# A change to a kernel

A Trainium2 kernel in raw Bass. Each change is traced through the code before it is run; then its result is given, and at the end why.

## The inputs

From the reference program:

~~~python
kernel_name = 'mk_gnn_resnorm_d1_gnn_r8_0c3a28'
_drawn_inputs = setup_inputs
def setup_inputs(seed: int=0):
    np.random.seed(seed)
    _w = jnp.asarray
    def _rec_inputs():
        import jax
        import jax.numpy as jnp
        _gk = jax.random.key(seed)
        x = -0.000202 + 1 * jax.random.normal(jax.random.fold_in(_gk, 1), (12500, 128), jnp.float32)
        src = jax.random.randint(jax.random.fold_in(_gk, 2), (200000,), 0, 12500, jnp.int32)
        dst = jnp.minimum((12500 * jax.random.uniform(jax.random.fold_in(_gk, 3), (200000,)) ** 2.0).astype(jnp.int32), 99999)
        _o = jnp.argsort(dst, stable=True)
        src = src[_o]
        dst = dst[_o]
        edge_attr_128 = 7.68618e-05 + 1.00005 * jax.random.normal(jax.random.fold_in(_gk, 11), (200000, 128), jnp.float32)
        return (x, src, dst, edge_attr_128)
    x, src, dst, edge_attr_128 = _rec_inputs()
    def _L0_gnn_setup():
        import jax, jax.numpy as jnp
        import numpy as np
        HIDDEN = 128
        HEADS = 8
        HEAD_DIM = HIDDEN // HEADS
        N_NODES = 6250
        N_EDGES = 62500
        key = jax.random.key(seed)
        ks = jax.random.split(key, 12)
        s = 1.0 / np.sqrt(HIDDEN)
        inp = {'edge_state': jax.random.normal(ks[0], (N_NODES, HIDDEN), jnp.float32), 'lg_edge_index': jax.random.randint(ks[1], (2, N_EDGES), 0, N_NODES, jnp.int64), 'angle_emb': jax.random.normal(ks[2], (N_EDGES, HIDDEN), jnp.float32), 'Wq': jax.random.normal(ks[3], (HIDDEN, HIDDEN), jnp.float32) * s, 'bq': jnp.zeros((HIDDEN,), jnp.float32), 'Wk': jax.random.normal(ks[4], (HIDDEN, HIDDEN), jnp.float32) * s, 'bk': jnp.zeros((HIDDEN,), jnp.float32), 'Wv': jax.random.normal(ks[5], (HIDDEN, HIDDEN), jnp.float32) * s, 'bv': jnp.zeros((HIDDEN,), jnp.float32), 'We': jax.random.normal(ks[6], (HIDDEN, HIDDEN), jnp.float32) * s, 'Wskip': jax.random.normal(ks[7], (HIDDEN, HIDDEN), jnp.float32) * s, 'bskip': jnp.zeros((HIDDEN,), jnp.float32), 'Wbeta': jax.random.normal(ks[8], (3 * HIDDEN, 1), jnp.float32) * s, 'ln_gamma': jnp.ones((HIDDEN,), jnp.float32), 'ln_beta': jnp.zeros((HIDDEN,), jnp.float32)}
        return inp
    _L0_gnn_all = _L0_gnn_setup()
    _L0_gnn_in = {k: v for k, v in _L0_gnn_all.items() if k in ('Wq', 'bq', 'Wk', 'bk', 'Wv', 'bv', 'We', 'Wskip', 'bskip', 'Wbeta', 'ln_gamma', 'ln_beta')}
    del _L0_gnn_all
    return {'x': x, 'src': src, 'dst': dst, 'edge_attr_128': edge_attr_128, 'L0_gnn_Wq': _L0_gnn_in['Wq'], 'L0_gnn_bq': _L0_gnn_in['bq'], 'L0_gnn_Wk': _L0_gnn_in['Wk'], 'L0_gnn_bk': _L0_gnn_in['bk'], 'L0_gnn_Wv': _L0_gnn_in['Wv'], 'L0_gnn_bv': _L0_gnn_in['bv'], 'L0_gnn_We': _L0_gnn_in['We'], 'L0_gnn_Wskip': _L0_gnn_in['Wskip'], 'L0_gnn_bskip': _L0_gnn_in['bskip'], 'L0_gnn_Wbeta': _L0_gnn_in['Wbeta'], 'L0_gnn_ln_gamma': _L0_gnn_in['ln_gamma'], 'L0_gnn_ln_beta': _L0_gnn_in['ln_beta']}
def setup_inputs(seed=0):
    import zlib
    import numpy as np
    out = dict(_drawn_inputs(seed))
    spreads = {'L0_gnn_bq': (0.0, 0.386),
     'L0_gnn_bk': (0.0, 0.8),
     'L0_gnn_bv': (0.0, 0.1),
     'L0_gnn_bskip': (0.0, 0.1),
     'L0_gnn_ln_gamma': (1.0, 0.2),
     'L0_gnn_ln_beta': (0.0, 0.1)}
    factors = {}
    for name, (base, spread) in spreads.items():
        noise = np.random.default_rng([zlib.crc32(name.encode()), seed]).standard_normal(out[name].shape)
        drawn = base * np.exp(spread * noise) if base else spread * noise
        out[name] = jnp.asarray(drawn.astype(out[name].dtype))
    for name, factor in factors.items():
        out[name] = (out[name] * factor).astype(out[name].dtype)
    return out
~~~

## The kernel

This version passes the check below. Parts that the changes do not touch are left out, as marked.

~~~python
import math
from contextlib import ExitStack
import concourse.bass as bass
from concourse import mybir
F32 = mybir.dt.float32
BF16 = mybir.dt.bfloat16
I32 = mybir.dt.int32
ALU = mybir.AluOpType
ACT = mybir.ActivationFunctionType
AX_X = mybir.AxisListType.X
RMAX = bass.bass_isa.ReduceOp.max
P = 128
H = 8
D = 16
C = H * D
N_NODES = 12500
N_EDGES = 200000
TILES_G = 4
EDGES_G = TILES_G * P
TILES_Q = 2 * TILES_G
PAIRS = 2 * -(-N_EDGES // (4 * EDGES_G))
# ... lines 22 to 27 stand in the diff
AC = C + H
PAIR = TILES_Q * P
FP = PAIRS // 2
FK = GROUPS // FP
LAG = 4
KEPT = 112
EPS = 1e-5
RANGE = 60.0
BIG = 1e30
TB = 3
TSLOTS = 4
TAB_ROUNDS = BLOCKS // TB
Q_ROUNDS = 4
ROUND = 4
KVQ_DMAS = 6
W_DMAS = 6
ZERO_DMAS = 11
ZERO_W = BLOCKS * AC // ZERO_DMAS
UNITS = OUT_BLOCKS // 2
ALL_UNITS = UNITS + 2
UW = 2 * P
CG = C + 1
STAGES = ("xr", "seen", "gate", "keep", "mix", "inv1", "off1", "unit", "turn", "bend", "back", "rows", "spread", "inv2",
          "off2", "norm", "out")
DELTAS = (0, 1, 0, 1, 0, 1, 0, 1, 1, 1, 0, 1, 0, 1, 0, 1, 1)
Q_UNITS = -(-ROWS // UW)
Q_AHEAD = 6
STEPS = PAIRS + 20
def plan():
    at, ready = {}, []
    p0 = 0
    for u in range(ALL_UNITS):
        if u < UNITS:
            done = PAIRS * math.sqrt(min(1.0, (u + 1) * UW / N_NODES))
# ... lines 62 to 68 stand in the diff
        for stage, delta in zip(STAGES, DELTAS):
            step += delta
            if stage == "out" and step + 2 <= PAIRS:
# ... lines 72 to 78 stand in the diff
    build = dict(zip(free, range(Q_AHEAD, Q_UNITS)))
    for q in range(PAIRS):
        rows = UW * max([Q_AHEAD] + [u + 1 for t, u in build.items() if t + 5 <= q])
        assert rows >= min(N_NODES + P, KEPT * (2 * q + 2) + P)
    return build
def build(nc, xT, x, eaT, srcT, dstT, dst, edgeT, w, out):
    ctx = ExitStack()
    with ctx:
        def sb(name, shape, dt=F32):
            return ctx.enter_context(nc.sbuf_tensor(name, shape, dt))
        def ps(name, shape):
            return ctx.enter_context(nc.psum_tensor(name, shape, F32))
        def sem(name):
            return ctx.enter_context(nc.semaphore(name))
        kv_tab = nc.dram_tensor("kv_tab", (ROWS, 2 * C), F32).ap()
        q_tab = nc.dram_tensor("q_tab", (ROWS, C), F32).ap()
        sum_tab = nc.dram_tensor("sum_tab", (ROWS, AC), F32).ap()
        first_tab = nc.dram_tensor("first_tab", (GROUPS, AC), F32).ap()
        max_tab = nc.dram_tensor("max_tab", (ROWS, H), F32).ap()
        rel_row = nc.dram_tensor("rel_row", (1, EDGES), BF16).ap()
        e_ps = [ps(f"e_ps{u}", [P, 512]) for u in range(2)]
        q_ps = [ps(f"q_ps{u}", [P, 512]) for u in range(2)]
        sum_ps = [ps(f"sum_ps{u}", [P, 512]) for u in range(2)]
        max_ps = ps("max_ps", [P, 512])
        neg_ps = max_ps[:, 256:257]
        wt_ps = ps("wt_ps", [P, 512])
        row_id = wt_ps[:, 256:257]
        wt = wt_ps[:, 0:2 * TILES_Q * H].rearrange("p (a t h) -> p a t h", a=4, t=TILES_G)
# ... lines 107 to 130 left out
        first = sb("first", [1, GROUPS])
        first_b = sb("first_b", [P, GROUPS])
# ... lines 133 to 139 left out
        kv = sb("kv", [P, 4, TILES_G, 2 * C])
# ... lines 141 to 145 left out
        dist_en = sb("dist_en", [P, 2, TILES_G, P], BF16)
        hot_en = sb("hot_en", [P, 4, TILES_G, P])
        kve = sb("kve", [P, 4, TILES_G, 2, C])
# ... lines 149 to 155 left out
        wv = sb("wv", [P, 4, TILES_G, AC])
        sums = sb("sums", [P, 4, AC])
# ... lines 158 to 168 left out
        alike = sb("alike", [FP, FK, GROUPS])
        lower = sb("lower", [FP, FK, GROUPS])
# ... lines 171 to 187 left out
        g_old = sums[:, 0, :]
        g_new = sums[:, 1, :]
# ... lines 190 to 211 left out
        u_sum = part(4, 2, AC)
# ... lines 213 to 229 left out
        assert carve[0] <= TILES * H
# ... lines 231 to 275 left out
        kv_ld = [sem(f"kv_ld{s}") for s in range(4)]
# ... lines 277 to 288 left out
        sums_ok = sem("sums_ok")
# ... lines 290 to 311 left out
        sums_st = sem("sums_st")
        rows_ld = [sem(f"rows_ld{p}") for p in range(2)]
# ... lines 314 to 357 left out
        g_ld = sem("g_ld")
        g_idx_ok = sem("g_idx_ok")
        g_get = [sem(f"g_get{k}") for k in range(4)]
        g_go = sem("g_go")
        g_pe = sem("g_pe")
        g_dve = sem("g_dve")
        g_act = sem("g_act")
        store_free = sem("store_free")
        wskip_ok = sem("wskip_ok")
        stats_in = sem("stats_in")
        block = ctx.enter_context(nc.Block())
        kv_rows = kv_tab.rearrange("(r p b) c -> p r (b c)", p=P, b=TB)
        ahead_rows = q_tab[0:Q_AHEAD * UW, :].rearrange("(r p b) c -> p r (b c)", p=P, b=TB)
        sum_rows = sum_tab.rearrange("(b p) c -> p b c", p=P)
        out_rows = out.rearrange("(b p) c -> p b c", p=P)
        dst_line = dst.rearrange("(one e) -> one e", one=1)
        later_rows = sum_tab[1:ROWS, :]
        sum_zero = sum_tab.rearrange("(p j) c -> p (j c)", p=P)
        rounds = PAIRS // ROUND
        tab_banks = [e_ps[0], e_ps[1], q_ps[0], q_ps[1], sum_ps[0], sum_ps[1]]
        G_OWN, G_EXP, G_WV, G_DVE = 4, 18, 20, 23
        H_DVE, H_ACT, H_PE = 14, 10, 3
        at, ready = plan()
        build = query_plan()
        SPOT_STEP = [t for t, us in at["xr"].items() if UNITS in us][0]
        def kve_head(q):
            return 3 * q + 1
        def head_rows(q):
# ... lines 386 to 391 stand in the diff
            return P if u < UNITS else FP
        def q_blocks(r):
            return min(2, BLOCKS - 2 * r)
        def q_rows(r):
            b = q_blocks(r)
            return q_tab[r * UW:r * UW + b * P, :].rearrange("(p b) c -> p b c", b=b)
        def unit_sums(u):
            return u_sum[:, u % 4, :, :] if u < UNITS else base[:, 2 * (u - UNITS):2 * (u - UNITS) + 2, :]
        xr_to = sum_ps[0][:, AC:AC + 2 * CG].rearrange("p (k c) -> p k c", k=2)
        turn_to = sum_ps[1][:, AC:AC + UW].rearrange("p (k c) -> p k c", k=2)
        spot_to = e_ps[0][:, 0:FK * FP].rearrange("p (k c) -> p k c", k=FK)
        late_to = e_ps[1][:, 0:UW].rearrange("p (k c) -> p k c", k=2)
        back_step = {u: t for t, us in at["back"].items() for u in us}
        def back_to(u):
            return late_to if back_step[u] >= PAIRS + 2 else turn_to
        @block.sync
        def _(sp):
            for k, name in enumerate(("Wk", "Wv", "Wq")):
                sp.dma_start(w_kvq[:, k * C:(k + 1) * C], w[name]).then_inc(kvq_ld, 16)
            for k, name in enumerate(("bk", "bv", "bq")):
                sp.dma_start(b_kvq[:, k * C:(k + 1) * C], w[name].partition_broadcast(P)).then_inc(kvq_ld, 16)
            def table_load(r):
                sp.dma_start(xt_buf[:, r % TSLOTS, :], xT[:, r * (TB * P):(r + 1) * (TB * P)]).then_inc(xt_ld[r % TSLOTS], 16)
            def table_store(r):
                sp.wait_ge(tab_ev, (r + 1) * TB)
                sp.dma_start(kv_rows[:, r:r + 1, :], tab_buf[:, r % TSLOTS, :, :].rearrange("p b c -> p (b c)").unsqueeze(1)
                             ).then_inc(tab_st[r % TSLOTS], 16)
            for r in range(TSLOTS):
# ... lines 420 to 452 left out
            def window(g):
                return sp.value_load(dst_all[0:1, g * TILES_G:g * TILES_G + 1], min_val=0, max_val=N_NODES)
            def load_edges(q):
                if q >= 2:
                    sp.wait_ge(e_ok, 2 * q - 2)
                sp.dma_start(ea[:, q % 2, :], eaT[:, q * PAIR:(q + 1) * PAIR]).then_inc(ea_ld[q % 2], 16)
            def load_row(q):
                if q >= 2:
                    sp.wait_ge(hotne_ok, 2 * q - 2)
                sp.dma_start(row_b[:, q % 2, :], rel_row[:, q * PAIR:(q + 1) * PAIR].to_broadcast([P, PAIR])
                             ).then_inc(row_ld[q % 2], 16)
            def load_queries(q):
                nodes = [window(2 * q + u) for u in range(2)]
                if q >= 2:
                    sp.wait_ge(q_ok, 2 * q - 2)
                    sp.sem_inc(store_free, 1)
                for u in range(2):
                    sp.dma_start(q_win[:, 2 * (q % 2) + u, :], q_tab[bass.ds(nodes[u], P), :]
                                 ).then_inc(qw_ld[q % 2], 16)
            def store(g):
                w0 = window(g)
                if g:
                    sp.wait_ge(sums_st, 16 * g)
                else:
                    sp.wait_ge(zero_st, 32)
                sp.sem_inc(store_free, 1)
                sp.wait_ge(sums_ok, g + 1)
# ... lines 480 to 485 stand in the diff
                for p in range(2):
# ... lines 487 to 493 stand in the diff
                    sp.wait_ge(back_mm, u - 7)
# ... lines 495 to 503 stand in the diff
            load_edges(0)
            sp.wait_ge(rel_st, 16)
            load_row(0)
            load_edges(1)
            load_row(1)
            sp.wait_ge(zeros_ok, 1)
            for row in (0, ROWS - P):
                sp.dma_start(sum_tab[row:row + P, :], zeros[:, 0:AC]).then_inc(zero_st, 16)
            sp.wait_ge(ahead_st, 16 * Q_ROUNDS)
            sp.wait_ge(flag_ok, 1)
            grouped = sp.value_load(flag[0:1, 0:1], min_val=0, max_val=1)
            with sp.If(grouped):
                for q in range(2):
                    load_queries(q)
# ... lines 518 to 523 stand in the diff
                    if 4 <= q < PAIRS + 4:
                        store(2 * q - 8)
                    if q - 5 in build:
                        queries_landed(build[q - 5])
                    if q < PAIRS:
                        load_queries(q)
                    if q - 4 in build:
                        store_queries(build[q - 4])
                    if q > 2 and q + 1 in build:
                        load_nodes(build[q + 1])
# ... lines 534 to 547 stand in the diff
                    sp.wait_ge(rows_out[p], 16 * ((UNITS + 3 - p) // 4))
                sp.wait_ge(spot_out, 16 * FK)
            with sp.Else():
                for r in range(Q_AHEAD, Q_UNITS):
                    load_nodes(r)
                    if r >= Q_AHEAD + 2:
                        store_queries(r - 2)
                for r in range(Q_UNITS - 2, Q_UNITS):
                    store_queries(r)
                for r in range(Q_UNITS - 4, Q_UNITS):
                    queries_landed(r)
                for p in range(2):
                    sp.wait_ge(ea_ld[p], 16)
                    sp.wait_ge(row_ld[p], 16)
                sp.wait_ge(zero_st, 32)
            sp.wait_ge(wide_ok, 1)
            general = sp.value_load(wide[0:1, 0:1], min_val=0, max_val=1)
            with sp.If(general):
                for k in range(ZERO_DMAS):
                    sp.dma_start(sum_zero[:, k * ZERO_W:(k + 1) * ZERO_W], zeros[:, :]).then_inc(g_init, 16)
                sp.wait_ge(g_low_ok, 1)
                sp.dma_start(max_tab.rearrange("(p j) h -> p (j h)", p=P), g_low).then_inc(g_init, 16)
                def tile_load(t):
                    sp.dma_start(g_ea, eaT[:, bass.ds(t * P, P)]).then_inc(g_ld, 16)
                    sp.dma_start(g_dst, dst_line[:, bass.ds(t * P, P)].to_broadcast([P, P])).then_inc(g_ld, 16)
                tile_load(0)
                with sp.Fori(1, TILES) as t:
                    for k in range(2):
# ... lines 576 to 586 left out
                    sp.wait_ge(h_st, 16 * b + 16)
                    sp.sem_inc(store_free, 1)
        @block.gpsimd
        def _(pool):
            pool.memset(zeros[:, :], 0.0).then_inc(zeros_ok, 1)
            pool.iota(iota_pn[:, :], [[-1, P]], base=0, channel_multiplier=1,
                      allow_small_or_imprecise_dtypes=True).then_inc(iota_ok, 1)
            pool.iota(iota_n[:, :], [[1, P]], base=0, channel_multiplier=0,
                      allow_small_or_imprecise_dtypes=True).then_inc(iota_ok, 1)
            pool.iota(part_id[:, :], [[0, 1]], base=0, channel_multiplier=1,
                      allow_small_or_imprecise_dtypes=True).then_inc(iota_ok, 1)
            pool.iota(pair_id[:, :], [[1, PAIRS]], base=0, channel_multiplier=-2,
                      allow_small_or_imprecise_dtypes=True).then_inc(iota_ok, 1)
            pool.wait_ge(setup, 9)
            pool.partition_all_reduce(bad_all[:, :], bad[:, 3:4], P, RMAX).then_inc(bad_ok, 1)
            pool.wait_ge(flag_ok, 1)
            grouped = pool.value_load(flag[0:1, 0:1], min_val=0, max_val=1)
            for r in range(TSLOTS):
                pool.wait_ge(tab_st[r], 16 * len(range(r, TAB_ROUNDS, TSLOTS)))
            def gather(q):
                par = q % 2
                for u in range(2):
                    s = 2 * par + u
                    for t in range(TILES_G):
                        if q >= 2 and u == 0 and t == 0:
                            pool.wait_ge(q_ok, 2 * (q - 2) + 2)
                            if q >= 3:
                                pool.wait_ge(kve_ok, kve_head(q - 3))
# ... lines 615 to 620 stand in the diff
                        ).then_inc(head_ld[q % 3] if u == t == 0 else kv_ld[s], 16)
            with pool.If(grouped):
                pool.wait_ge(ix_ld, 16)
                for q in range(PAIRS):
                    gather(q)
                pool.wait_ge(kve_ok, kve_count(GROUPS - 3))
                for k in range(FK):
                    pool.indirect_dma_start(
# ... lines 629 to 635 stand in the diff
                        in_offset=bass.IndirectOffsetOnAxis(ap=edge_i[:, 0, k:k + 1], axis=0),
                    ).then_inc(base_ld, 16)
            pool.wait_ge(wide_steps, 2)
            pool.partition_all_reduce(spread[:, 2:4], spread[:, 0:2], P, RMAX).then_inc(spread_ok, 1)
            with pool.If(grouped):
                pool.wait_ge(put_ok, 1)
                for p in range(4):
                    pool.wait_ge(rows_out[p], 16 * ((UNITS + 3 - p) // 4))
                for k in range(FK):
                    u = UNITS + k // 2
                    if k % 2 == 0:
                        pool.wait_ge(norm_ok, u + 1)
                    pool.indirect_dma_start(
                        out=out[:, :], out_offset=bass.IndirectOffsetOnAxis(ap=put_i[:, k:k + 1], axis=0),
                        in_=u_row[0:FP, u % 4, k % 2, :], in_offset=None, bounds_check=OUT_BLOCKS * P - 1, oob_is_err=False,
                    ).then_inc(spot_out, 16)
            pool.wait_ge(wide_ok, 1)
            general = pool.value_load(wide[0:1, 0:1], min_val=0, max_val=1)
            with pool.If(general):
                def tile_rows(t):
                    pool.sem_inc(g_go, 1)
                    pool.tensor_copy(g_idx[:, 0:1], src_all[:, bass.ds(t, 1)]).then_inc(g_idx_ok, 1)
                    pool.tensor_copy(g_idx[:, 1:2], dst_all[:, bass.ds(t, 1)]).then_inc(g_idx_ok, 1)
                    pool.wait_ge(g_idx_ok, 2 * t + 2)
                    pool.sem_inc(g_go, 1)
                    for k, (to, table, col) in enumerate(((g_kv, kv_tab, 0), (g_q, q_tab, 1), (g_old, sum_tab, 1),
                                                          (g_old_max[:, :], max_tab, 1))):
                        pool.indirect_dma_start(
# ... lines 664 to 684 left out
        def _(pe):
# ... lines 686 to 697 left out
            pe.matmul(max_ps[:, 0:GROUPS], ones_f[:, :], first[:, :], start=True, stop=True).then_inc(first_mm, 1)
# ... lines 699 to 707 left out
            def edge_part(q, par, u, i, first_use):
# ... lines 709 to 711 left out
                if not first_use:
                    pe.wait_ge(kve_ok, kve_count(g - 2))
                for t in range(TILES_G):
                    mm = pe.matmul(e_ps[u][:, t * P:(t + 1) * P],
                                   ea[:, par, (u * TILES_G + t) * P:(u * TILES_G + t + 1) * P], we[:, :],
                                   start=True, stop=True)
                mm.then_inc(e_ok, 1)
            def q_spread(q, par, u, i, first_use):
# ... lines 720 to 723 left out
                if not first_use:
                    pe.wait_ge(prod_ok, g - 1)
                for t in range(TILES_G):
# ... lines 727 to 742 left out
            seen = {"xr": 0, "turn": 0, "back": 0, "query": 0}
# ... lines 744 to 751 left out
            def project(u, t):
                m = height(u)
                if u < UNITS:
                    pe.wait_ge(rows_ld[u % 2], 32 * (u // 2 + 1))
                else:
                    pe.wait_ge(spot_ev, u - UNITS + 1)
                pe.wait_ge(sums_ok, min(2 * t - 3, GROUPS))
# ... lines 759 to 764 left out
                seen["xr"] = u + 1
            def turn_free(t):
                pe.wait_ge(sums_ok, min(2 * t - 2, GROUPS))
# ... lines 768 to 779 left out
            def turn_back(u, t):
# ... lines 781 to 783 left out
                if back_step[u] >= PAIRS + 2:
                    pe.wait_ge(kve_ok, kve_count(GROUPS - 1))
# ... lines 786 to 791 left out
            def node_sums(q, par, u, first_use=False):
                g = 2 * q + u
                s = 2 * par + u
                if u == 0:
                    if seen["xr"]:
                        pe.wait_ge(xr_ev, seen["xr"])
                    if seen["query"]:
                        pe.wait_ge(qrow_ev, seen["query"])
                    for n in due("xr", q + 1):
                        project(n, q + 1)
                    if q + 1 in build:
                        if q:
                            pe.wait_ge(sums_ok, 2 * q - 1)
                        make_queries(build[q + 1])
                else:
                    if seen["turn"]:
                        pe.wait_ge(bend_ok, seen["turn"])
                    if seen["back"]:
                        pe.wait_ge(row_ev, seen["back"])
                    for n in due("turn", q + 1):
                        turn(n, q + 1)
                    for n in due("back", q + 1):
                        turn_back(n, q + 1)
                pe.wait_ge(hoten_ok, g + 1)
                pe.wait_ge(denom_ok, q + 1)
                pe.wait_ge(wv_ok, g + 1)
                if not first_use:
                    pe.wait_ge(sums_ok, g - 1)
                for t in range(TILES_G):
                    mm = pe.matmul(sum_ps[u][:, 0:AC], hot_en[:, s, t, :], wv[:, s, t, :], start=(t == 0),
# ... lines 822 to 833 stand in the diff
                if spread:
                    max_spread(q - LAG + 1, 1 - par, q - 1, q - LAG + 1)
                if top:
                    top_row(q - 1, 1 - par, min(max(q - LAG + 2, 1), PAIRS - LAG))
            with pe.If(grouped):
                for u in range(2):
                    edge_part(0, 0, u, 0, True)
                for u in range(2):
                    q_spread(0, 0, u, 0, True)
                for u in range(2):
                    edge_part(1, 1, u, 0, False)
                top_row(0, 0)
                max_spread(0, 0, 1)
                for u in range(2):
                    q_spread(1, 1, u, 0, False)
                step(1, 1, 0, first_use=True, top=False, spread=False)
                step(2, 0, 1, spread=False)
                step(3, 1, 1, spread=False)
                for i in range(1, rounds - 1):
                    for k in range(ROUND):
                        step(ROUND * i + k, k % 2, (ROUND // 2) * i + k // 2)
                for q in range(PAIRS - ROUND, PAIRS):
                    step(q, q % 2, q // 2, last=q == PAIRS - 1, spread=q - LAG + 1 < PAIRS - LAG)
                for u in range(2):
                    node_sums(PAIRS - 1, 1, u)
                top_row(PAIRS - 1, 1, PAIRS - LAG)
                max_spread(PAIRS - 1, 1, PAIRS, PAIRS - LAG)
                def fix_sums():
                    pe.wait_ge(mask_ok, 2 * FK + 2)
                    pe.wait_ge(prod_ok, GROUPS)
                    pe.wait_ge(firsts_ok, 2)
                    for k in range(FK):
                        for m in range(FK):
                            mm = pe.matmul(q_ps[k // 2][0:FP, (k % 2) * AC:(k % 2 + 1) * AC], alike[:, m, k:GROUPS:FK],
                                           firsts[:, m, :], start=(m == 0), stop=(m == FK - 1))
                        mm.then_inc(fix_mm, 1)
                def spot_turn():
                    pe.wait_ge(spot_ld, 16 * FK)
                    pe.wait_ge(kve_ok, kve_count(GROUPS - 1))
# ... lines 873 to 875 left out
                for t in range(PAIRS + 1, STEPS):
                    for n in due("xr", t):
                        project(n, t)
                    for n in due("turn", t):
                        turn(n, t)
                    for n in due("back", t):
# ... lines 882 to 914 left out
        def _(act):
# ... lines 916 to 921 left out
            def edge_distance(q, u, first_use=False):
                g = 2 * q + u
                if not first_use:
                    act.wait_ge(hoten_ok, g - 1)
                for t in range(TILES_G):
                    last = act.activation(dist_en[:, u, t, :], iota_n[:, :], ACT.Abs,
                                          bias=neg_rel[:, bass.ds(g * TILES_G + t, 1)])
                last.then_inc(disten_ok, 1)
# ... lines 930 to 939 left out
            def weights(q, par, copies, reuse=True):
# ... lines 941 to 944 left out
                act.wait_ge(hotne_ok, min(2 * q + 4, GROUPS))
# ... lines 946 to 952 left out
            def sums_out(q, par, u, i=None):
                g = 2 * q + u
                act.wait_ge(sum_ok, g + 1)
                if i is not None:
                    act.wait_ge(sums_st, 16 * (g - 3))
                    act.wait_ge(rows_st[par], 16 * i)
                act.copy(sums[:, 2 * par + u, :], sum_ps[u][:, 0:AC]).then_inc(sums_ok, 1)
# ... lines 960 to 984 left out
            def gate_exp(u):
# ... lines 986 to 988 left out
                for k in range(2):
                    last = act.activation(u_gate[0:m, 1, u % 8, k:k + 1], u_gate[0:m, 0, u % 8, k:k + 1], ACT.Exp,
                                          scale=-1.0, bias=u_xr[0:m, u % 3, k, C:CG])
                last.then_inc(gexp_ok, 1)
            def keep(u):
                m = height(u)
                act.wait_ge(gate_ready, u + 1)
                for k in range(2):
                    last = act.mul(unit_sums(u)[0:m, k, 0:C], unit_sums(u)[0:m, k, 0:C], u_gate[0:m, 4, u % 8, k:k + 1])
                last.then_inc(keep_ok, 1)
# ... lines 999 to 1007 left out
            def normal(u, which, rows, done):
                m = height(u)
                act.wait_ge(off_ok[which], u + 1)
                for k in range(2):
                    last = act.activation(rows[0:m, k, :], rows[0:m, k, :], ACT.Identity,
                                          bias=u_off[0:m, which, u % 8, k:k + 1], scale=u_inv[0:m, which, u % 8, k:k + 1])
                last.then_inc(done, 1)
            def banks_out(t):
                for u in due("seen", t):
# ... lines 1017 to 1019 left out
                for u in due("bend", t):
                    bend(u)
                for u in due("rows", t):
                    fetch_rows(u)
            def unit_part(t):
                for u in due("seen", t):
                    gate_exp(u)
                for u in due("keep", t):
                    keep(u)
                for u in due("inv1", t):
                    inverse(u, 0)
                for u in due("inv2", t):
                    inverse(u, 1)
                for u in due("unit", t):
                    normal(u, 0, u_mix[:, u % 3, :, :], unit_ok)
                for u in due("norm", t):
                    normal(u, 1, u_row[:, u % 4, :, :], norm_ok)
            def spot_out_of_bank():
                act.wait_ge(spot_mm, 1)
                for v in range(2):
                    u = UNITS + v
# ... lines 1041 to 1059 left out
            with act.If(grouped):
# ... lines 1061 to 1074 left out
                for t in range(PAIRS, STEPS):
# ... lines 1076 to 1119 left out
        def _(dve):
# ... lines 1121 to 1141 left out
            dve.tensor_copy(first[:, :], dst_all[0:1, 0:TILES:TILES_G]).then_inc(setup, 1)
# ... lines 1143 to 1148 left out
            dve.tensor_copy(first_b[:, :], max_ps[:, 0:GROUPS]).then_inc(setup, 1)
# ... lines 1150 to 1156 left out
            rel3 = neg_rel[:, :].rearrange("p (g t) -> p g t", t=TILES_G)
            dve.tensor_tensor(rel3, first_b[:, :].unsqueeze(2).to_broadcast([P, GROUPS, TILES_G]), rel3,
# ... lines 1159 to 1184 left out
                                     ).then_inc(put_ok, 1)
            table_rows(14)
            dve.tensor_reduce(bad[:, 1:2], neg_rel[:, :], AX_X, ALU.min, negate=True).then_inc(low_ok, 1)
            dve.wait_ge(low_ok, 3)
            dve.tensor_scalar(bad[:, 1:2], bad[:, 1:2], float(-KEPT), None, ALU.add).then_inc(setup, 1)
            dve.wait_ge(setup, 8)
            dve.tensor_reduce(bad[:, 3:4], bad[:, 0:3], AX_X, ALU.max).then_inc(setup, 1)
            for r in range(15, TAB_ROUNDS):
                table_rows(r)
            dve.memset(eps_b[:, :], EPS).then_inc(eps_ok, 1)
            dve.wait_ge(w_ld, 16 * W_DMAS)
            dve.tensor_tensor(w_out[:, :], wbeta[:, 0, :], wbeta[:, 2, :], ALU.add).then_inc(gate_ok, 1)
            dve.tensor_tensor(w_skip[:, :], wbeta[:, 2, :], wbeta[:, 1, :], ALU.subtract).then_inc(gate_ok, 1)
            dve.wait_ge(gate_ok, 2)
            dve.tensor_tensor_reduce(skip_junk[:, :], wskip[:, 0:C], w_skip[:, :], 1.0, 0.0, ALU.mult, ALU.add,
                                     wskip[:, C:CG]).then_inc(wskip_ok, 1)
            dve.tensor_copy(skip_row[:, 0:C], bskip[0:1, :])
            dve.wait_ge(wskip_ok, 1)
            dve.tensor_tensor_reduce(skip_junk[0:1, :], bskip[0:1, :], w_skip[0:1, :], 1.0, 0.0, ALU.mult, ALU.add,
                                     skip_row[:, C:CG]).then_inc(wskip_ok, 1)
            dve.tensor_copy(bq_row[:, :], b_kvq[0:1, 2 * C:3 * C]).then_inc(bqrow_ok, 1)
            dve.wait_ge(ident_ok, 1)
            dve.tensor_scalar(ident2, ident[:, :], 2.0, None, ALU.mult).then_inc(ident2_ok, 1)
            dve.wait_ge(bad_ok, 1)
            dve.tensor_scalar(flag[:, :], bad_all[:, :], 0.0, None, ALU.is_le).then_inc(flag_ok, 1)
            dve.wait_ge(flag_ok, 1)
            grouped = dve.value_load(flag[0:1, 0:1], min_val=0, max_val=1)
            def keys_values(q, par, u, i, reuse):
# ... lines 1213 to 1219 stand in the diff
                if reuse:
                    dve.wait_ge(wv_ok, g - 3)
                e4 = e_ps[u][:, :].rearrange("p (t c) -> p t c", c=C).unsqueeze(2)
                if u == 0:
                    dve.tensor_tensor(kve[:, s, 0, :, :], head_rows(q).rearrange("p (a c) -> p a c", a=2),
# ... lines 1225 to 1231 stand in the diff
            def products(q, par, u, first_use):
                g = 2 * q + u
                s = 2 * par + u
                dve.wait_ge(q_ok, g + 1)
                dve.wait_ge(kve_ok, kve_count(g))
                if not (first_use and par == 0):
                    dve.wait_ge(logit_ok, g - 1)
                dve.tensor_tensor(prod[:, u, :].rearrange("p (t c) -> p t c", c=C),
                                  q_ps[u][:, :].rearrange("p (t c) -> p t c", c=C),
                                  kve[:, s, :, 0, :], ALU.mult).then_inc(prod_ok, 1)
            def logits(q, par, u):
                g = 2 * q + u
                dve.wait_ge(prod_ok, g + 1)
                if q >= ROUND:
                    dve.wait_ge(denom_ok, q - ROUND + 1)
                dve.tensor_reduce(ring[:, q % ROUND, u * (TILES_G * H):(u + 1) * (TILES_G * H)],
                                  prod[:, u, :].rearrange("p (h d) -> p h d", d=D), AX_X, ALU.add).then_inc(logit_ok, 1)
            def pair_top(q, par, reuse=True):
                dve.wait_ge(logit_ok, 2 * q + 2)
                if reuse:
                    dve.wait_ge(topT_ok, q - 1)
                dve.tensor_reduce(top[:, par:par + 1], ring[:, q % ROUND, :], AX_X,
                                  ALU.max).then_inc(top_ok, 1)
                dve.tensor_reduce(lows[:, bass.ds(q, 1)], ring[:, q % ROUND, :], AX_X,
                                  ALU.min, negate=True).then_inc(lows_ok, 1)
            def pair_max(q, par, spread):
                dve.wait_ge(topT_ok, q + 1)
# ... lines 1259 to 1265 left out
            def weighted(q, par, u, reuse):
# ... lines 1267 to 1271 left out
                dve.tensor_tensor(wv[:, s, :, 0:C].rearrange("p t (h d) -> p t h d", d=D),
                                  kve[:, s, :, 1, :].rearrange("p t (h d) -> p t h d", d=D),
                                  wt[:, s, :, :].unsqueeze(3).to_broadcast([P, TILES_G, H, D]),
# ... lines 1275 to 1283 left out
            def attention(u):
                m = height(u)
                rows = unit_sums(u)
                if u < UNITS:
                    dve.wait_ge(rows_ld[u % 2], 32 * (u // 2 + 1))
# ... lines 1289 to 1300 left out
                for k in range(2):
                    last = dve.tensor_tensor_reduce(u_junk[0:m, k, :], rows[0:m, k, 0:C], w_out[0:m, :], 1.0, 0.0, ALU.mult,
                                                    ALU.add, u_gate[0:m, 0, u % 8, k:k + 1])
                last.then_inc(score_ok, 1)
# ... lines 1305 to 1313 left out
            def statistics(u, which, rows):
                m = height(u)
                s = 2 * (u % 8)
                for k in range(2):
                    last = dve.bn_stats(u_bn[0:m, which, s + k, :], rows[0:m, k, :])
                last.then_inc(bn_ok[which], 1)
                dve.wait_ge(bn_ok[which], u + 1)
                for k in range(2):
                    last = dve.bn_aggr(u_mv[0:m, which, s + k, :], u_bn[0:m, which, s + k, :])
                last.then_inc(mv_ok[which], 1)
# ... lines 1324 to 1329 left out
            def mix(u):
# ... lines 1331 to 1334 left out
                for k in range(2):
                    last = dve.scalar_tensor_tensor(u_mix[0:m, u % 3, k, :], u_xr[0:m, u % 3, k, 0:C],
                                                    u_gate[0:m, 3, u % 8, k:k + 1], unit_sums(u)[0:m, k, 0:C],
                                                    ALU.mult, ALU.add)
                last.then_inc(mix_ok, 1)
# ... lines 1340 to 1344 left out
            def unit_part(t):
                for u in due("spread", t):
                    row_spread(u)
                for u in due("xr", t):
                    attention(u)
                for u in due("gate", t):
                    gate(u)
                for u in due("off1", t):
                    offset(u, 0)
                for u in due("off2", t):
                    offset(u, 1)
                for u in due("mix", t):
# ... lines 1357 to 1376 left out
            with dve.If(grouped):
# ... lines 1378 to 1426 left out
                for t in range(PAIRS, STEPS):
# ... lines 1428 to 1442 left out
            def general_tile(t):
# ... lines 1444 to 1457 left out
                assert done[0] == G_OWN
# ... lines 1459 to 1475 left out
                assert done[0] == G_EXP
# ... lines 1477 to 1481 left out
                assert done[0] == G_WV
# ... lines 1483 to 1488 left out
                assert done[0] == G_DVE
# ... lines 1490 to 1507 left out
                    tied(dve.tensor_scalar(h_gate[:, 4:5], h_gate[:, 3:4], -1.0, 1.0, ALU.mult, ALU.add), 7)
                    dve.wait_ge(h_act, H_ACT * b + 3)
                    tied(dve.scalar_tensor_tensor(h_mix, h_xr[:, 0:C], h_gate[:, 3:4], h_sum[:, 0:C], ALU.mult, ALU.add), 8)
                    tied(dve.bn_stats(h_bn, h_mix), 9)
                    dve.sem_inc(stats_in, 1)
                    tied(dve.bn_aggr(h_mv, h_bn), 10)
                    dve.wait_ge(h_act, H_ACT * b + 5)
                    tied(dve.scalar_tensor_tensor(h_var[:, 1:2], h_mv[:, 0:1], -1.0, h_var[:, 0:1], ALU.mult, ALU.mult), 11)
                    dve.wait_ge(h_pe, H_PE * b + 3)
                    tied(dve.bn_stats(h_bn, e_ps[0][:, 0:C]), 12)
                    dve.sem_inc(stats_in, 1)
                    tied(dve.bn_aggr(h_mv, h_bn), 13)
                    dve.wait_ge(h_act, H_ACT * b + 9)
                    tied(dve.scalar_tensor_tensor(h_var[:, 3:4], h_mv[:, 0:1], -1.0, h_var[:, 2:3], ALU.mult, ALU.mult), 14)
_WEIGHTS = ("Wq", "bq", "Wk", "bk", "Wv", "bv", "We", "Wskip", "bskip", "Wbeta", "ln_gamma", "ln_beta")
def kernel(**inputs):
    import numpy as np
    import concourse.bacc as bacc
    from concourse.bass_utils import run_bass_kernel_spmd
    x = np.zeros((ROWS, C), np.float32)
    x[:N_NODES] = inputs["x"]
    ea = np.zeros((C, EDGES), np.float32)
    ea[:, :N_EDGES] = np.asarray(inputs["edge_attr_128"]).T
    src = np.zeros(EDGES, np.int32)
    src[:N_EDGES] = inputs["src"]
    dst = np.full(EDGES, N_NODES, np.int32)
    dst[:N_EDGES] = inputs["dst"]
# ... lines 1535 to 1541 stand in the diff
        "x": x, "xT": np.ascontiguousarray(x.T), "eaT": ea,
        "srcT": np.ascontiguousarray(src.reshape(TILES, P).T),
        "dstT": np.ascontiguousarray(dst.reshape(TILES, P).T),
        "dst": dst, "edgeT": np.ascontiguousarray(edges.reshape(4, FP, FK).transpose(1, 0, 2)),
    }
    for name in _WEIGHTS:
        a = np.ascontiguousarray(inputs["L0_gnn_" + name])
        arrays["w_" + name] = a.reshape(-1) if name == "Wbeta" else a
    nc = bacc.Bacc("TRN2", target_bir_lowering=False, num_devices=1)
    aps = {n: nc.dram_tensor(n, a.shape, mybir.dt.from_np(a.dtype), kind="ExternalInput").ap()
           for n, a in arrays.items()}
    out = nc.dram_tensor("out", (OUT_BLOCKS * P, C), F32, kind="ExternalOutput").ap()
    build(nc, aps["xT"], aps["x"], aps["eaT"], aps["srcT"], aps["dstT"], aps["dst"], aps["edgeT"],
          {n: aps["w_" + n] for n in _WEIGHTS}, out)
    r = run_bass_kernel_spmd(nc, [arrays], core_ids=[0])
    return r.results[0]["out"][:N_NODES]
~~~

## The check

Each version is built for the chip and then run in the instruction-level simulator with its race detector on. The run must end, and the outputs must be finite and agree with the reference within bounds. A version can fail by a data race, a semaphore race, a deadlock, NaN or inf, wrong values, a read of memory that it has not written, or a refusal by the build. The simulator fills memory that was never written with NaN and refuses most reads of bytes that still belong to an earlier tile.

## Change 1, to the kernel above

~~~diff
--- before.py
+++ after.py
@@ -22,6 +22,8 @@
 GROUPS = 2 * PAIRS
 TILES = GROUPS * TILES_G
 EDGES = TILES * P
+REAL_TILES = -(-N_EDGES // P)
+REAL_GROUPS = -(-REAL_TILES // TILES_G)
 BLOCKS = 99
 ROWS = BLOCKS * P
 OUT_BLOCKS = 98
@@ -62,7 +64,7 @@
             p0 = max(p0 + 1, math.ceil(done + 5.2))
             if p0 < PAIRS + 4:
                 p0 += p0 % 2
-            ready.append(min(GROUPS, 2 * p0 - 8))
+            ready.append(min(REAL_GROUPS, 2 * p0 - 8))
         else:
             p0 += 1
         step = p0
@@ -72,7 +74,7 @@
                 step += 2
             at.setdefault(stage, {}).setdefault(step, []).append(u)
     last = max(max(steps) for steps in at.values())
-    assert last < STEPS and max(ready) == GROUPS
+    assert last < STEPS and max(ready) == REAL_GROUPS == GROUPS - 1
     return at, ready
 def query_plan():
     free = [t for t in range(1, PAIRS) if t not in plan()[0]["xr"]]
@@ -386,6 +388,8 @@
             return kv_spare[:, :] if q % 3 == 2 else kv[:, 2 * (q % 3), 0, :]
         def kve_count(g):
             return 3 * (g // 2) + 2 + g % 2
+        def real_tiles(g):
+            return max(0, min(TILES_G, REAL_TILES - g * TILES_G))
         def due(stage, t):
             return at[stage].get(t, [])
         def height(u):
@@ -480,6 +484,8 @@
                 sp.dma_start(later_rows[bass.ds(w0, KEPT), :], sums[1:1 + KEPT, g % 4, :]).then_inc(sums_st, 16)
             def store_first(q):
                 par = q % 2
+                if 2 * q + 1 >= REAL_GROUPS:
+                    sp.wait_ge(sums_ok, 2 * q + 2)
                 sp.dma_start(first_tab[2 * q:2 * q + 2, :].rearrange("(one u) c -> one u c", one=1),
                              sums[0:1, 2 * par:2 * par + 2, :]).then_inc(rows_st[par], 16)
             def load_firsts():
@@ -487,7 +493,6 @@
                     sp.wait_ge(rows_st[p], 16 * (PAIRS // 2))
                 sp.dma_start(firsts[:, :, :], first_tab.rearrange("(p k) c -> p k c", k=FK)).then_inc(firsts_ld, 16)
             def load_unit(u):
-                sp.wait_ge(sums_st, 16 * ready[u])
                 if u >= 4:
                     sp.wait_ge(mix_ok, u - 3)
                 if u >= 8:
@@ -495,9 +500,10 @@
                 if u >= 2:
                     sp.wait_ge(att_ok, u - 1)
                     sp.wait_ge(xr_mm, u - 1)
-                sp.dma_start(u_sum[:, u % 4, :, :], sum_rows[:, 2 * u:2 * u + 2, :]).then_inc(rows_ld[u % 2], 16)
                 sp.dma_start(u_xt[:, u % 8, :, :], xT[:, u * UW:(u + 1) * UW].rearrange("p (k c) -> p k c", k=2)
                              ).then_inc(rows_ld[u % 2], 16)
+                sp.wait_ge(sums_st, 16 * ready[u])
+                sp.dma_start(u_sum[:, u % 4, :, :], sum_rows[:, 2 * u:2 * u + 2, :]).then_inc(rows_ld[u % 2], 16)
             def store_unit(u):
                 sp.wait_ge(norm_ok, u + 1)
                 sp.dma_start(out_rows[:, 2 * u:2 * u + 2, :], u_row[:, u % 4, :, :]).then_inc(rows_out[u % 4], 16)
@@ -518,6 +524,8 @@
                 for r in range(Q_AHEAD, Q_AHEAD + 3):
                     load_nodes(r)
                 load_row(2)
+                held = []
+                last_loads = {PAIRS + 4: [u for u in range(UNITS) if ready[u] == REAL_GROUPS]}
                 for q in range(2, STEPS):
                     if q < PAIRS:
                         load_edges(q)
@@ -534,14 +542,20 @@
                     if q + 1 < PAIRS:
                         load_row(q + 1)
                     if 4 <= q < PAIRS + 4:
-                        store(2 * q - 7)
+                        if 2 * q - 7 < REAL_GROUPS:
+                            store(2 * q - 7)
                         store_first(q - 4)
                     if q == PAIRS + 4:
                         load_firsts()
-                    for u in due("xr", q):
-                        if u < UNITS:
-                            load_unit(u)
-                    for u in due("out", q):
+                    for u in due("xr", q) if q < PAIRS + 4 else last_loads.pop(q, []):
+                        load_unit(u)
+                    late = due("out", q)
+                    if PAIRS < q < PAIRS + 4:
+                        held.extend(late)
+                        late = []
+                    elif q == PAIRS + 4:
+                        late = held + late
+                    for u in late:
                         if u < UNITS:
                             store_unit(u)
                 for p in range(4):
@@ -615,6 +629,8 @@
                         elif q >= 2 and t == 1 - u:
                             pool.wait_ge(kve_ok, kve_count(2 * q + u - 4))
                         tile = (2 * q + u) * TILES_G + t
+                        if tile >= REAL_TILES:
+                            continue
                         pool.indirect_dma_start(
                             out=head_rows(q) if u == t == 0 else kv[:, s, t, :], out_offset=None, in_=kv_tab[:, :],
                             in_offset=bass.IndirectOffsetOnAxis(ap=src_all[:, tile:tile + 1], axis=0),
@@ -629,7 +645,7 @@
                         out=spot_x[:, k, :], out_offset=None, in_=x[:, :],
                         in_offset=bass.IndirectOffsetOnAxis(ap=edge_i[:, 0, k:k + 1], axis=0),
                     ).then_inc(spot_ld, 16)
-                pool.wait_ge(sums_st, 16 * GROUPS)
+                pool.wait_ge(sums_st, 16 * REAL_GROUPS)
                 for k in range(FK):
                     pool.indirect_dma_start(
                         out=base[:, k, :], out_offset=None, in_=sum_tab[:, :],
@@ -822,12 +838,12 @@
                                    stop=(t == TILES_G - 1))
                 mm.then_inc(sum_ok, 1)
             def step(q, par, i, sums=True, first_use=False, last=False, top=True, spread=True):
+                if sums:
+                    for u in range(2):
+                        node_sums(q - 1, 1 - par, u, first_use)
                 if not last:
                     for u in range(2):
                         edge_part(q + 1, 1 - par, u, i + par, False)
-                if sums:
-                    for u in range(2):
-                        node_sums(q - 1, 1 - par, u, first_use)
                 if not last:
                     for u in range(2):
                         q_spread(q + 1, 1 - par, u, i + par, False)
@@ -1213,7 +1229,7 @@
                 g = 2 * q + u
                 s = 2 * par + u
                 if u:
-                    dve.wait_ge(kv_ld[s], 16 * TILES_G * (i + 1))
+                    dve.wait_ge(kv_ld[s], 16 * (TILES_G * i + real_tiles(g)))
                 else:
                     dve.wait_ge(head_ld[q % 3], 16 * (q // 3 + 1))
                 dve.wait_ge(e_ok, g + 1)
@@ -1225,7 +1241,7 @@
                                       e4[:, 0, :, :].to_broadcast([P, 2, C]), ALU.add).then_inc(kve_ok, 1)
                 a = 1 - u
                 if u == 0:
-                    dve.wait_ge(kv_ld[s], 16 * (TILES_G - 1) * (i + 1))
+                    dve.wait_ge(kv_ld[s], 16 * ((TILES_G - 1) * i + real_tiles(g) - 1))
                 dve.tensor_tensor(kve[:, s, a:TILES_G, :, :],
                                   kv[:, s, a:TILES_G, :].rearrange("p t (a c) -> p t a c", a=2),
                                   e4[:, a:TILES_G, :, :].to_broadcast([P, TILES_G - a, 2, C]), ALU.add).then_inc(kve_ok, 1)
@@ -1535,7 +1551,7 @@
     first = dst[::EDGES_G]
     stored = np.full(GROUPS, 2 * ROWS, np.int32)
     for u, groups in enumerate(plan()[1]):
-        if groups < GROUPS:
+        if groups < REAL_GROUPS:
             stored[u * FK] = first[groups]
     edges = np.stack([first, np.append(first[1:], 2 * ROWS), np.append(-1, first[:-1]), stored]).astype(np.int32)
     arrays = {
~~~

### Trace

1. Hunks in order.
 - Constants: adds `REAL_TILES` and `REAL_GROUPS`.
 - plan: caps `ready` at `REAL_GROUPS`, with a new assert.
 - Adds helper `real_tiles`.
 - `store_first`: adds a `sums_ok` wait for the last pair.
 - `load_unit`: the `sums_st` wait and the `u_sum` load move behind the `u_xt` load.
 - sync loop: skips the store of the last group, gathers the last unit loads at q = PAIRS+4, and holds some output stores back.
 - gather: skips padding tiles (`kv`, `kv_ld`).
 - Pool's `sums_st` wait before `base` falls to `REAL_GROUPS`.
 - PE `step`: `node_sums(q - 1)` now precedes `edge_part(q + 1)`.
 - DVE: two `kv_ld` waits use `real_tiles`.
 - Host: `stored` compares with `REAL_GROUPS`.

2. Constants. PAIRS = 2*ceil(200000/2048) = 196, GROUPS = 392, TILES = 1568. REAL_TILES = ceil(1562.5) = 1563 and REAL_GROUPS = ceil(390.75) = 391. Group 390 has tiles 1560..1562 real and 1563 padding; group 391 is all padding. The assert needs max(ready) = 391 = GROUPS - 1. The last unit has p0 = ceil(201.2) = 202, and min(391, 396) = 391, so it holds.

3. Skipped gathers against the DVE counts.
 - Slot 3 (odd q, u=1): pairs 1..193 give 97*4 = 388 DMAs. Pair 195 gives none. The wait for g = 391, with i = 97, is 16*(388+0), which is exact.
 - Slot 2 (u=0): its head goes to `head_ld`, so 97*3 = 291 DMAs come earlier. Tiles 1561 and 1562 add two, making 293. The wait is 16*(291+3-1) = 16*293, also exact.
 - For g < 390, `real_tiles` is 4 and both formulas reduce to the old ones. Tile 1560 is real, so the head still arrives.
 - The Pool waits stand above `continue`, so none is lost.

4. Does DVE then read unwritten bytes? `kv[:, 2, 3, :]` and `kv[:, 3, 0:4, :]` were filled by pair 193, whose full counts were already waited for. The data is stale but finite. The padding destination is 12500, `ea` is zero there, and the result keeps only `[:N_NODES]`. Stale values have the size of ordinary keys, so the range test sees nothing unusual. No NaN and no uninitialised read comes from this.

5. Missing store of group 391. It used to write rows 12501..12612. Unit 48 reads rows 12288..12543, and the start-up zeroing covers only 0..127 and 12544..12671. Who writes rows 12501..12543? Group 390 starts at edge 199680, at about 12500*(0.9984)^2 = 12460, varying by a few nodes. Its store covers about 12461..12572, which includes those rows; its padding edges lie about 40 rows into the window, inside KEPT. Closed by `store(2 * q - 8)` at q = 199.

6. Counts of `sums_st`. The total is now 16*391. `sums_out` for g = 391 asks for 16*388, units at most 16*391, and Pool 16*REAL_GROUPS. All can be reached. `store_first(195)` reads sums slots 2 and 3. It lost the wait inside store(391), and `sp.wait_ge(sums_ok, 2 * q + 2)` restores 392. For pair 194, store(389) still waits.

7. Partition of the loads. The final p0 values are: unit 44 at 194, 45 at 196, 46 at 198, 47 at 200, 48 at 202, spots at 203 and 204. Before q = 200, `due("xr", q)` yields units 0..46 and no spots, so dropping `if u < UNITS` is harmless. `last_loads` is {200: [47, 48]}. Every unit is loaded once.

8. Unit 48 moves from step 202 to 200. Besides `sums_st`, its waits are `mix_ok` 45, `back_mm` 41, `att_ok` 47 and `xr_mm` 47. The latest of these is unit 46's attention and projection at step 198. `u_sum` slot 0 belonged to unit 44, closed by the mix wait. `rows_ld[0]` may receive unit 48's increments only after unit 46's readers have passed, closed by the `att_ok` and `xr_mm` waits.

9. Held output stores. Output steps are p0+10, plus 2 while that stays within 196: unit 39 at 196, 40 at 196, 41 at 198, 42 at 200. Only unit 41 is held, from 198 to 200. Could SP, blocked at q = 200 on work of step 198, be needed by that work? Row slot 1 is wanted again by unit 45, whose rows stage is at 203. Stages through 202 reuse only slots of units up to 40, already stored. `load_firsts` also comes before the blocking load. No cycle appears here.

10. Reordered `load_unit`. For unit 0, p0 = 34 and ready is 60. SP has already run store(60) and store(61) at that step, so `sums_st` had reached 976 before either load. The early `u_xt` DMA therefore goes no earlier than before for units 0..46. For 47 and 48 the other waits guard the `u_xt` slot.

11. PE order. PE now needs `wv_ok` 2q, `denom_ok` q and the hot matrices for pair q-1 before issuing `edge_part(q + 1)`. Does DVE wait for `e_ok` of pair q+1 before producing them? `keys_values` with reuse waits `wv_ok, g - 3`: for pair q+1, u=0, that is 2q-1, so the weighting of (q-1, 0) comes first; u=1 needs (q-1, 1). This shows weighting (q-1, 1) precedes keys (q+1, 1), but not that it precedes keys (q+1, 0). An interleaving weight 0, keys 0, weight 1, keys 1 would deadlock. The DVE loop is left out, so this place stays open. Weighting both halves and then building both is equally consistent with the printed waits.

12. Other effects of that move. Projections at PE step q need SP step q; edges for q+1 came from SP step q+1, so the new order asks less of SP first. `e_ps` is still guarded by `kve_ok, kve_count(g - 2)`; `node_sums` writes `sum_ps` under `sums_ok, g - 1`. The PSUM page of the Trainium skill demands ordering between engines on one bank and quadrant, and these waits, with the `xr_ev`, `qrow_ev`, `bend_ok` and `row_ev` waits in `node_sums`, supply it.

13. Host: old `ready` values below 392 are even and at most 388, so `groups < REAL_GROUPS` selects the same units. Pool's `base` gather follows all 391 remaining stores.

14. Weighing. Every changed count matches its increments, and the dropped store's rows 12501..12543, which unit 48 reads, are covered by group 390. The riskiest new access is unit 48's load of rows 12501..12543, closed by store(390) and `sums_st, 16 * ready[u]`. The remaining risk is a deadlock from the PE reorder, which no printed line establishes. The forecast is a pass.

Verdict before the run: it passes the check (chance of passing: 80 in 100).

### Result

The version passed the check. It also gave the right result on a Trainium2 chip.

## Why change 1 passed

A near version failed with a data race:

~~~text
RaceCondition: Single-core race (core 0)
WRITE(sums) without proper synchronization with prior op READ(sums) that updates rows_st1 to 1568, but this WRITE only waited on rows_st1 >= 1552. The prior op is SDMA packets on HWDGE queue of SP (qSPDynamicHW) engines 0 (#1682 on engine 0).
Prior Instruction I-15081 :  SP DMACopy out=[dt.float32@first_tab_set+53040:[[272, 1], [1, 272]]] in=[dt.float32@sums_set+272:[[544, 1], [1, 272]]] queue=qSPDynamicHW mode=Copy oob_is_err=True cce_op=AluOpType.bypass single_packet=False ant_dge_precooked=True  update:S[rows_st1]+=16
[cut]
~~~

From that version to this one:

~~~diff
--- before.py
+++ after.py
@@ -485,4 +485,6 @@
             def store_first(q):
                 par = q % 2
+                if 2 * q + 1 >= REAL_GROUPS:
+                    sp.wait_ge(sums_ok, 2 * q + 2)
                 sp.dma_start(first_tab[2 * q:2 * q + 2, :].rearrange("(one u) c -> one u c", one=1),
                              sums[0:1, 2 * par:2 * par + 2, :]).then_inc(rows_st[par], 16)
~~~

The easiest break is the row-0 store of the last pair. It reads two `sums` slots, and group 391 is no longer stored. In the kernel before the change `store(2 * q - 7)` ran just before `store_first(q - 4)`, and its `sp.wait_ge(sums_ok, g + 1)` held SP until ACT had filled the second slot. The new `if 2 * q - 7 < REAL_GROUPS:` skips that call for group 391, wait included. `store(390)` waits only for `sums_ok` 391, which covers slot 2, not slot 3.

The near version lacks the replacement wait. Its message fits `store_first(195)`: offset 53040 is 390 × 136, the source starts at `sums_set+272` (slot 2), and 1568 is 16 × 98, the 98th odd-pair store. The write had waited for 1552 = 16 × 97, which is `act.wait_ge(rows_st[par], 16 * i)` with i = 97. The writer is not named in the printed part; it is likely ACT's copy of group 391 into slot 3.

`sp.wait_ge(sums_ok, 2 * q + 2)` waits for 392 when q is 195, so the read follows the write. The rule, from code and message: a DMA must wait for the producer of every slot it reads. The near version on a chip: not run.

The trace in hindsight. The forecast was right. Step 6 decided it: it named the wait lost with `store(391)`, the slots read and the value 392 that replaces it, which is the near version's fault. Recounted and holding: the gather counts 388 and 293, `last_loads` {200: [47, 48]}, unit 41 alone held, and rows of about 12461..12572 from `store(390)`.

Step 11 left the PE reorder open because the DVE loop is left out; the completed simulator run and the right chip result settle that this order does not deadlock. Step 4's remark on the range test also rests on left-out lines; the passing outputs are consistent with it. Step 14 ranked unit 48's load as the riskiest access, while the near run puts the sharper risk at `store_first`.

To carry over. When a change skips a DMA for padding work, list the waits inside the skipped call and check whether a later transfer on the same issuing engine relied on them for a slot it still reads.
